# Final layer's tail: residual loaded per unit, units finished in a new order, the last full unit split into two parts

A Trainium2 kernel in raw Bass, reviewed for correctness before it was run.

## The reference

~~~python
import numpy as np
import jax
import jax.numpy as jnp
def _softmax(x, axis=-1):
    return jax.nn.softmax(x, axis=axis)
def _gelu(x):
    return jax.nn.gelu(x, approximate=True)
def _silu(x):
    return jax.nn.silu(x)
def _sigmoid(x):
    return jax.nn.sigmoid(x)
def _layernorm(x, axis=-1, eps=1e-05):
    m = jnp.mean(x, axis=axis, keepdims=True)
    v = jnp.var(x, axis=axis, keepdims=True)
    return (x - m) / jnp.sqrt(v + eps)
def _scatter_add(tgt, idx, src, axis=0):
    return tgt.at[idx].add(src)
def _segment_sum(src, seg, n):
    return jax.ops.segment_sum(src, seg, n)
kernel_name = 'mk_gnn_preln_d1_gnn_r32_9c816e'
def setup_inputs(seed: int=0):
    np.random.seed(seed)
    _w = jnp.asarray
    def _rec_inputs():
        import jax
        import jax.numpy as jnp
        _gk = jax.random.key(seed)
        x = -0.0003713 + 1 * jax.random.normal(jax.random.fold_in(_gk, 1), (3125, 128), jnp.float32)
        _s = jax.random.randint(jax.random.fold_in(_gk, 2), (50000,), 0, 3125, jnp.int32)
        _d = jax.random.randint(jax.random.fold_in(_gk, 3), (50000,), 0, 3125, jnp.int32)
        _loop = jnp.arange(3125, dtype=jnp.int32)
        src = jnp.concatenate([_s, _d, _loop])
        dst = jnp.concatenate([_d, _s, _loop])
        _o = jnp.argsort(dst, stable=True)
        src = src[_o]
        dst = dst[_o]
        edge_attr_16 = jax.random.uniform(jax.random.fold_in(_gk, 11), (103125, 16), jnp.float32, 0.0, 1)
        return (x, src, dst, edge_attr_16)
    x, src, dst, edge_attr_16 = _rec_inputs()
    def _L0_gnn_setup():
        import jax, jax.numpy as jnp
        import numpy as np
        N_NODES = 3125
        N_EDGES = 50000
        EMB = 128
        EDGE_F = 16
        BN_EPS = 1e-05
        def _gin_conv(x, src, dst, edge_attr, w1, b1, bn_w, bn_b, w2, b2, ew, eb):
            edge_emb = edge_attr @ ew.T + eb
            n = x.shape[0]
            agg_x = jax.ops.segment_sum(x[src], dst, num_segments=n) + x
            agg_e = jax.ops.segment_sum(edge_emb, dst, num_segments=n) + eb
            h = jnp.concatenate([agg_x, agg_e], axis=1)
            h = h @ w1.T + b1
            mean = jnp.mean(h, axis=0)
            var = jnp.mean((h - mean) ** 2, axis=0)
            h = (h - mean) * jax.lax.rsqrt(var + BN_EPS) * bn_w + bn_b
            h = jax.nn.relu(h)
            return h @ w2.T + b2
        key = jax.random.key(seed)
        ks = jax.random.split(key, 12)
        s = 0.05
        x = jax.random.normal(ks[0], (N_NODES, EMB), jnp.float32)
        edge_attr = jax.random.uniform(ks[1], (N_EDGES, EDGE_F), jnp.float32)
        edge_index = jax.random.randint(ks[2], (2, N_EDGES), 0, N_NODES, jnp.int32)
        W1 = jax.random.normal(ks[3], (5, 2 * EMB, 2 * EMB), jnp.float32) * s
        B1 = jax.random.normal(ks[4], (5, 2 * EMB), jnp.float32) * s
        BNW = jax.random.uniform(ks[5], (5, 2 * EMB), jnp.float32, 0.5, 1.5)
        BNB = jax.random.normal(ks[6], (5, 2 * EMB), jnp.float32) * s
        W2 = jax.random.normal(ks[7], (5, EMB, 2 * EMB), jnp.float32) * s
        B2 = jax.random.normal(ks[8], (5, EMB), jnp.float32) * s
        EW = jax.random.normal(ks[9], (5, EMB, EDGE_F), jnp.float32) * s
        EB = jax.random.normal(ks[10], (5, EMB), jnp.float32) * s
        return {'x': x, 'edge_attr': edge_attr, 'W1': W1, 'B1': B1, 'BNW': BNW, 'BNB': BNB, 'W2': W2, 'B2': B2, 'EW': EW, 'EB': EB, 'edge_index': edge_index}
    _L0_gnn_all = _L0_gnn_setup()
    _L0_gnn_in = {k: v for k, v in _L0_gnn_all.items() if k in ('W1', 'B1', 'BNW', 'BNB', 'W2', 'B2', 'EW', 'EB')}
    del _L0_gnn_all
    return {'x': x, 'src': src, 'dst': dst, 'edge_attr_16': edge_attr_16, 'L0_gnn_W1': _L0_gnn_in['W1'], 'L0_gnn_B1': _L0_gnn_in['B1'], 'L0_gnn_BNW': _L0_gnn_in['BNW'], 'L0_gnn_BNB': _L0_gnn_in['BNB'], 'L0_gnn_W2': _L0_gnn_in['W2'], 'L0_gnn_B2': _L0_gnn_in['B2'], 'L0_gnn_EW': _L0_gnn_in['EW'], 'L0_gnn_EB': _L0_gnn_in['EB']}
def reference(x, src, dst, edge_attr_16, L0_gnn_W1, L0_gnn_B1, L0_gnn_BNW, L0_gnn_BNB, L0_gnn_W2, L0_gnn_B2, L0_gnn_EW, L0_gnn_EB):
    import jax
    import jax.numpy as jnp
    def _L0_gnn_ref(x, edge_attr, W1, B1, BNW, BNB, W2, B2, EW, EB, edge_index):
        import jax, jax.numpy as jnp
        import numpy as np
        N_NODES = 3125
        N_EDGES = 50000
        EMB = 128
        EDGE_F = 16
        BN_EPS = 1e-05
        def _gin_conv(x, src, dst, edge_attr, w1, b1, bn_w, bn_b, w2, b2, ew, eb):
            edge_emb = edge_attr @ ew.T + eb
            n = x.shape[0]
            agg_x = jax.ops.segment_sum(x[src], dst, num_segments=n) + x
            agg_e = jax.ops.segment_sum(edge_emb, dst, num_segments=n) + eb
            h = jnp.concatenate([agg_x, agg_e], axis=1)
            h = h @ w1.T + b1
            mean = jnp.mean(h, axis=0)
            var = jnp.mean((h - mean) ** 2, axis=0)
            h = (h - mean) * jax.lax.rsqrt(var + BN_EPS) * bn_w + bn_b
            h = jax.nn.relu(h)
            return h @ w2.T + b2
        src, dst = (edge_index[0], edge_index[1])
        h = x
        for l in range(5):
            h = _gin_conv(h, src, dst, edge_attr, W1[l], B1[l], BNW[l], BNB[l], W2[l], B2[l], EW[l], EB[l])
            if l < 4:
                h = jax.nn.relu(h)
        return h
    edge_index = jnp.stack([src, dst])
    h = jnp.maximum(_layernorm(x, axis=-1), 0.0)
    x = x + _L0_gnn_ref(h, edge_attr_16, L0_gnn_W1, L0_gnn_B1, L0_gnn_BNW, L0_gnn_BNB, L0_gnn_W2, L0_gnn_B2, L0_gnn_EW, L0_gnn_EB, edge_index)
    return x
_drawn_inputs = setup_inputs
def setup_inputs(seed=0):
    import zlib
    import numpy as np
    out = dict(_drawn_inputs(seed))
    spreads = {}
    factors = {}
    for name, (base, spread) in spreads.items():
        noise = np.random.default_rng([zlib.crc32(name.encode()), seed]).standard_normal(out[name].shape)
        drawn = base * np.exp(spread * noise) if base else spread * noise
        out[name] = jnp.asarray(drawn.astype(out[name].dtype))
    for name, factor in factors.items():
        out[name] = (out[name] * factor).astype(out[name].dtype)
    return out
~~~

## The kernel before

This version passed the check below.

Parts that the change does not touch are left out, as marked.

~~~python
import concourse.bass as bass
from concourse import mybir
from contextlib import ExitStack
P = 128
N_NODES, D = 3125, 128
N_EDGES, EDGE_F = 103125, 16
HID = 2 * D
LAYERS = 5
EPS = 1e-5
NODE_TILES = -(-N_NODES // P)
LAST_ROWS = N_NODES - (NODE_TILES - 1) * P
REC = 1 + EDGE_F
GW = 3
SG = 6
SC = SG * GW
COLS = 25 * 7 * SC
STRIPS = COLS // SC
GROUPS = COLS // GW
CHUNKS = 7
CW = COLS // CHUNKS
CSTRIPS = CW // SC
WIN_G = P
WIN = 2 * P
STEP = 8
AW = NODE_TILES * GW
AP = AW + 1
SLOTS = 2
DST_SLOTS = 2
CNT_BANKS = 3
FIRSTS = -(-N_EDGES // WIN) - 1
LIN = (FIRSTS + 1) * WIN
PAIRS = LIN + WIN
FAR = 1 << 20
STRIPS0, GB = 10, 126
BLOCK0 = STRIPS0 * SG
BLOCKS = 1 + -(-(GROUPS - BLOCK0) // GB)
KEYG = BLOCK0 + (BLOCKS - 1) * GB
CHUNK_GROUPS = GROUPS // CHUNKS
OV = 2
KEYS = KEYG + OV * CHUNKS
ROW_TILES = 33
RUN = 11
TILES = ROW_TILES * NODE_TILES
STEPS = -(-(-(-N_EDGES // P)) // RUN)
DW = 40
LEAD = 6
ATTR_PARTS = ((0, 2), (2, 4), (4, 9), (9, 16), (16, 25))
DST_ROWS = (13, 12)
ORDER = -(-N_EDGES // P)
SELF_TILE = TILES
BATCH = 5
PAD_TILES = TILES + NODE_TILES
BATCHES = PAD_TILES // BATCH
UNITS = -(-NODE_TILES // 4)
UW = 4 * P
TERMS = 6
SK = TERMS * REC
PIECES = 2
UPPER = 64
LW = 504
WIDTHS = [min(LW, N_NODES - c * LW) for c in range(CHUNKS)]
WARM_START, WARM_TAIL = 45, 4
LATE = 4
HALVES = [(c, h) for c in range(LATE) for h in range(2)] + [(c, h) for h in range(2) for c in range(LATE, CHUNKS)]
EVICTED = 2 * LATE + 1
FIRST_UNITS = 4
ACT_RELUS, DVE_RELUS = 12, 2
LN_SCALE = 1024.0
TOP = 2.0 ** 14
ALU = mybir.AluOpType
ACT = mybir.ActivationFunctionType
F32, BF16, FP16, I32 = mybir.dt.float32, mybir.dt.bfloat16, mybir.dt.float16, mybir.dt.int32
AX = mybir.AxisListType
W1A, W2T, B1, BNW, BNB, B2 = 0, 256, 512, 514, 516, 518
WP_COLS = 646
W1B, EWB = 0, 256
MP_COLS = 256 + SK
PLUS1, S_A, S_B, M_A, M_B, EPSC, ZERO, LAST, STACK = 0, 1, 2, 3, 4, 5, 6, 7, 8
C_COLS = STACK + SK
ds = bass.ds
STAGE, DST_AT, TAB_AT, X_AT, ATTR_AT = 616, 1640, 1706, 1772, 2028
SUMS_AT, SQUARES_AT, SHIFT_AT, NORM_AT = 7, 20, 34, 36
BOUNDS_TILE = 14
PICK_AT, OV_KEYS_AT, CHECK_AT = 32, 45, 74
PAIR = 2
OV_AT = (56, 60, 74, 98, 124, 148, 170)
SPARE_ROWS, LO_AT = 6, 2250
# ... lines 88 to 131 left out
def gin_program(nc, x, first, dst_lin, pair_lin, order, dst_win, src, dst, attr, consts, wpack, mpack, out, rest_dram, starts, picks):
    assert COLS % CHUNKS == 0 and CW % SC == 0 and CHUNKS % 2 == 1 and UNITS % 2 == 1
    assert SG * AW <= 512 and PAD_TILES % BATCH == 0 and TILES * P >= N_EDGES and STEPS * RUN <= TILES
    with ExitStack() as whole:
        def sem(name):
            return whole.enter_context(nc.semaphore(name))
        def sb(ctx, name, shape, dt):
            return ctx.enter_context(nc.sbuf_tensor(name, shape, dt))
        banks = [whole.enter_context(nc.psum_tensor(f"bank{i}", [P, 512], F32)) for i in range(8)]
# ... lines 141 to 173 left out
        w2_scaled = sem("w2_scaled")
        def edge_weight_product(pe, bank):
            return nc.tensor.matmul(bank[0:SK, 0:HID], mp[:, EWB:EWB + SK], mp[:, W1B:W1B + HID], start=True, stop=True,
                                    skip_group_check=True)
        def edge_weight_pieces(V, steps, mt, bank):
            m_a, m_b = cst[0:SK, M_A:M_A + 1], cst[0:SK, M_B:M_B + 1]
            steps.then(V.tensor_copy(m6[:, :], bank[0:SK, 0:HID]))
# ... lines 181 to 186 left out
        def bound_parts(V, steps, uw, ab, ub):
# ... lines 188 to 192 left out
            V.tensor_tensor(parts, parts, ub.unsqueeze(2).to_broadcast([P, 2, D]), ALU.mult).then_inc(uw_done, 1)
        def bounds(pe, l, ones, uw, bank):
            pe.wait_ge(uw_done, l + 1)
            for h in range(2):
                last = nc.tensor.matmul(bank[:, 0:D], ones, uw[:, h * P:(h + 1) * P], start=(h == 0), stop=(h == 1))
            last.then_inc(bound, 1)
        def scale_of_bound(V, dve, steps, row, bank, l):
            steps.then(absolute(V, row[:, 0, :], wp[:, B2:B2 + D]))
            dve.wait_ge(bound, l + 1)
# ... lines 202 to 210 left out
        def scale_back(V, steps, row):
            steps.then(V.tensor_scalar(row[:, 3, :], row[:, 2, :], 1.0 / TOP, None, ALU.mult))
            steps.then(V.tensor_tensor(row[:, 1, :], row[:, 3, :], ident[:, :], ALU.mult))
            V.tensor_reduce(inv[:, 0:1], row[:, 1, :], AX.X, ALU.add).then_inc(w2_scaled, 1)
        with ExitStack() as ctx:
            key_a = sb(ctx, "key_a", [P, KEYS, 2], BF16)
# ... lines 217 to 363 left out
            def equal(out, values, key, n, j):
                pairs = values[:, 0:n].rearrange("p (c t) -> p c t", t=2)
                return nc.vector.tensor_tensor(out.rearrange("p (j c t) -> p j c t", j=j, t=2),
                                               pairs.unsqueeze(1).to_broadcast([P, j, n // 2, 2]),
                                               key.unsqueeze(2).to_broadcast([P, j, n // 2, 2]), ALU.is_equal)
            def agg0_products(k, c, bank, stop):
                for s in pieces_of(k):
                    last = nc.tensor.matmul(bank[:, 0:CW], hp[:, k, s, :], adj[:, k, ds(c * CW, CW)],
# ... lines 372 to 381 left out
            with nc.Block() as block:
                @block.sync
                def _(sp):
                    sp.dma_start(first_i, first.partition_broadcast(P)).then_inc(s_first, 16)
                    at = 0
                    for h in range(2):
# ... lines 388 to 404 left out
                    sp.dma_start(x_st[0:LAST_ROWS, NODE_TILES - 1, :],
                                 x[(NODE_TILES - 1) * P:N_NODES, :]).then_inc(s_x, 16)
                    for m in range(3, len(ATTR_PARTS)):
                        attr_rows(m)
# ... lines 409 to 427 left out
                    for c in range(CHUNKS):
# ... lines 429 to 431 left out
                        sp.dma_start(adj[UPPER:UPPER + LAST_ROWS, NODE_TILES - 1, c * CW:(c + 1) * CW],
                                     adj[0:LAST_ROWS, NODE_TILES - 1, c * CW:(c + 1) * CW]).then_inc(s_copy, 16)
                    sp.wait_ge(s_copy, 16 * CHUNKS)
                @block.gpsimd
                def _(pool):
                    nc.gpsimd.iota(thr[:, 0:1], [[0, 1]], base=0, channel_multiplier=GW,
                                   allow_small_or_imprecise_dtypes=True)
# ... lines 439 to 450 left out
                    nc.gpsimd.iota(iota_d, [[1, DW]], base=0, channel_multiplier=0,
                                   allow_small_or_imprecise_dtypes=True).then_inc(s_iota, 1)
                    pool.wait_ge(s_ident0, 1)
                    nc.gpsimd.affine_select(out=ident[:, :], in_=ident[:, :], compare_op=ALU.not_equal, fill=1.0,
                                            base=0, pattern=[[-1, P]], channel_multiplier=1).then_inc(s_ident, 1)
                    def rows(b):
                        pool.wait_ge(s_lidx, min(b, 2) + 1)
                        nc.gpsimd.indirect_dma_start(row_st(b), None, dst_lin.rearrange("(r w) -> r w", w=WIN),
                                                     bass.IndirectOffsetOnAxis(row_i[0:in_block(b), b:b + 1], 0)
                                                     ).then_inc(s_row[b], 16)
                    def pairs(b):
                        pool.wait_ge(s_start, b + 1)
                        nc.gpsimd.indirect_dma_start(pair_st(b), None, pair_lin,
                                                     bass.IndirectOffsetOnAxis(start_i[0:in_block(b), b:b + 1], 0)
                                                     ).then_inc(s_pair[b], 16)
                    def overflow_pairs():
                        pool.wait_ge(s_pick, 1)
                        for i in range(OV):
                            nc.gpsimd.indirect_dma_start(ov_pair[:, i * 2 * WIN_G:(i + 1) * 2 * WIN_G], None, pair_lin,
                                                         bass.IndirectOffsetOnAxis(pick_i[:, i:i + 1], 0)
                                                         ).then_inc(s_ovp[i], 16)
                    def low_piece(i):
                        pool.wait_ge(s_hi, i + 1)
                        nc.gpsimd.tensor_tensor(units(hp, i)[:, :, 1, :], units(x_st, i), units(hp, i)[:, :, 0, :],
                                                ALU.subtract).then_inc(hp_done, 1)
                    def add_overflow(c):
                        if c == 0:
                            pool.wait_ge(s_pcol, 16)
                        cols = [pool.value_load(ov_col[0:1, n:n + 1], min_val=c * CW, max_val=(c + 1) * CW - GW)
                                for n in range(c * OV, (c + 1) * OV)]
                        pool.wait_ge(s_ev, max(strip_at((c + 1) * CSTRIPS - 1), overflow_at(c)) + 1)
                        for i, col in enumerate(cols):
                            nc.gpsimd.tensor_tensor(adj[:, :, ds(col, GW)], adj[:, :, ds(col, GW)],
                                                    ov_st[:, i * AW:(i + 1) * AW].rearrange("p (k m) -> p k m", m=GW),
                                                    ALU.add).then_inc(s_ov, 1)
                    nc.gpsimd.iota(tab.rearrange("p k (r q) -> p k r q", r=3), [[P, NODE_TILES], [43, 3], [4, RUN]],
                                   base=-17, channel_multiplier=0,
# ... lines 488 to 497 left out
                    for u in range(STRIPS):
                        if u == PICK_AT:
                            pool.wait_ge(s_step, 3 * SPARE_ROWS)
                            nc.gpsimd.iota(iota_g, [[1, CHUNK_GROUPS]], base=0, channel_multiplier=0,
                                           allow_small_or_imprecise_dtypes=True).then_inc(s_thr, 1)
# ... lines 503 to 508 left out
                        if u == CHECK_AT:
                            pool.wait_ge(s_order, 32)
                            pool.wait_ge(s_step, STEPS)
                            for h in range(2):
                                nc.gpsimd.tensor_tensor(moved[h], order_st(h)[:, 1:], order_st(h)[:, 0:ORDER // 2],
                                                        ALU.subtract).then_inc(s_moved, 1)
                    pool.wait_ge(s_ov, OV * CHUNKS)
                @block.vector
                def _(dve):
                    V = nc.vector
# ... lines 519 to 533 left out
                    def block_starts(b):
# ... lines 535 to 538 left out
                        V.scalar_tensor_tensor(start_i[0:n, b:b + 1], count1[0:n, b:b + 1], float(WIN),
                                               count2[0:n, b:b + 1], ALU.mult, ALU.add).then_inc(s_start, 1)
                    def make_keys(pair, hi, rel, lo, a, firsts):
                        V.tensor_scalar(hi, pair[:, :, 0], 7, 3, ALU.logical_shift_right, ALU.logical_shift_left)
                        for cut, first_dst in firsts:
                            last = V.tensor_scalar(rel[:, cut], pair[:, cut, 1], first_dst, -1.0, ALU.subtract, ALU.max)
                        steps.then(last)
                        V.scalar_tensor_tensor(lo, hi, -float(P // STEP), pair[:, :, 0], ALU.mult, ALU.add).then_inc(s_key, 1)
                        V.scalar_tensor_tensor(a, rel, float(GW), hi, ALU.min, ALU.add).then_inc(s_key, 1)
                    def keys(b):
                        dve.wait_ge(s_pair[b], 16)
                        make_keys(pair_st(b).rearrange("p (e c) -> p e c", c=2), hi_st(b), rel_st(b), lo_st(b), a_st(b),
                                  [(slice(0, WIN_G), thr[0:in_block(b), b:b + 1])])
                    def pick_overfull():
# ... lines 553 to 569 left out
                        V.tensor_scalar(pick_col, pick_j, float(GW), thr[0:CHUNKS, BLOCKS:BLOCKS + 1], ALU.mult,
                                        ALU.add).then_inc(s_pick, 1)
                    def overflow_keys():
                        for i in range(OV):
# ... lines 574 to 609 left out
                    for u in range(STRIPS):
# ... lines 611 to 640 left out
                        if u == NORM_AT + 4 * UNITS + 1:
                            dve.wait_ge(s_hi, UNITS)
                            V.tensor_tensor(half_of(1), x_st[0:LAST_ROWS, NODE_TILES - 1, :], half_of(0),
                                            ALU.subtract).then_inc(hp_done, 1)
                        if u == CHECK_AT + 16:
                            dve.wait_ge(s_chk0, 1)
                            dve.wait_ge(s_off, 4)
                            V.tensor_reduce(bad[:, 6:7], bad[:, 0:6], AX.X, ALU.add).then_inc(s_bad, 1)
                        if u == CHECK_AT + 24:
                            dve.wait_ge(s_all, 1)
# ... lines 651 to 662 left out
                def _(pe):
                    def transpose_keys(bank, at, st, n):
                        return nc.tensor.matmul(bank[:, at:at + n], st, ident[0:n, 0:n], start=(at == 0), stop=True,
                                                skip_group_check=True)
                    def transposes(b):
# ... lines 668 to 678 left out
                        last.then_inc(s_tr, 1)
                    def counts(n, batch, first, tiles, own=None):
                        pe.wait_ge(s_oh, batch + 1)
                        if n >= CNT_BANKS:
# ... lines 683 to 730 left out
                    for u in range(STRIPS):
# ... lines 732 to 760 left out
                        for c, k in agg0_steps(u):
                            if k == 0:
                                pe.wait_ge(s_ov, OV * (c + 1))
                                pe.wait_ge(hp_done, UNITS)
                                if c >= 2:
                                    pe.wait_ge(s_agg0_ev, c - 1)
# ... lines 767 to 787 left out
                def _(act):
# ... lines 789 to 804 left out
                    def high_piece(i):
                        act.wait_ge(s_y, min(4 * i + 4, NODE_TILES))
                        nc.scalar.activation(units(hp, i)[:, :, 0, :], units(x_st, i), ACT.Copy).then_inc(s_hi, 1)
                    def chunk_out(c):
# ... lines 809 to 927 left out
            GCHAIN = 3
            with nc.If(general > 0):
                with nc.Block() as block:
                    @block.sync
                    def _(sp):
# ... lines 933 to 946 left out
                        last_rest = rest_dram[:, (NODE_TILES - 1) * COLS:NODE_TILES * COLS]
                        sp.dma_start(last_rest[UPPER:UPPER + LAST_ROWS, :], last_rest[0:LAST_ROWS, :]).then_inc(s_gcopy, 16)
                        sp.wait_ge(s_gcopy, 16)
                        sp.dma_start(adj[UPPER:UPPER + LAST_ROWS, NODE_TILES - 1, :],
                                     adj[0:LAST_ROWS, NODE_TILES - 1, :]).then_inc(s_gcopy, 16)
                        sp.wait_ge(s_gcopy, 32)
                        with sp.Fori(0, CHUNKS) as c:
# ... lines 954 to 956 left out
                    @block.gpsimd
                    def _(pool):
                        nc.gpsimd.memset(g_zero, 0.0)
                        nc.gpsimd.iota(g_first, [[GW, SG]], base=0, channel_multiplier=0,
# ... lines 961 to 964 left out
                    def _(dve):
                        V = nc.vector
                        dve.wait_ge(s_gset, 1)
                        with dve.Fori(0, STRIPS) as u:
                            with dve.Fori(0, BATCHES) as t:
# ... lines 970 to 989 left out
                                dve.wait_ge(s_gcnt, u * BATCHES + t + 1)
                            V.tensor_scalar(g_first, g_first, float(SC), None, ALU.add).then_inc(s_gnext, 1)
                            dve.wait_ge(s_gev, u + 1)
                            for g in range(SG):
# ... lines 994 to 1068 left out
        with ExitStack() as ctx:
# ... lines 1070 to 1072 left out
            row = sb(ctx, "bound_row", [P, 4, D], F32)
            ones = sb(ctx, "ones2", [P, P], F32)
            stats = sb(ctx, "bn_stats", [P, 2, CHUNKS * 6], F32)
            small = sb(ctx, "bn_small", [P, 28], F32)
            mv = small[:, 0:4].rearrange("p (h s) -> p h s", h=2)
            ab = small[:, 4:8]
            sd, rstd, scale, ub = (small[:, a:a + 2] for a in range(8, 16, 2))
            means, ms, shift = (small[:, a:a + 4].rearrange("p (h s) -> p h s", h=2) for a in range(16, 28, 4))
            x_res = hp_t[:, 0:2 * NODE_TILES * D].bitcast(F32).rearrange("p (k f) -> p k f", k=NODE_TILES)
            agg_ps, edge_ps, bound_ps = (banks[3], banks[0]), banks[1], banks[2]
            w2_ps = banks[0:FIRST_UNITS]
            w1_ps = [banks[4:6], banks[6:8]]
            def w1_bank(c, h):
                if (c, h) == (CHUNKS - 1, 1):
                    return w1_ps[0][0][:, P:P + WIDTHS[c]]
                return w1_ps[c % 2][h][:, 0:WIDTHS[c]]
            def columns(c):
                return slice(c * LW, c * LW + WIDTHS[c])
            l_x = sem("residual_loaded")
            rest_loaded = sem("count_rest_loaded")
            rest_free = sem("count_rest_buffer_free")
            ones_done = sem("ones_made")
            agg_done = sem("agg_done")
            agg_ev = sem("agg_evacuated")
            w1_done = sem("w1_done")
            h1_ev = sem("h1_evacuated")
            st_done = sem("bn_stats_done")
            mv_done = sem("bn_moments_done")
            sd_done = sem("bn_deviation_done")
            dve_relu_done = sem("dve_relu_done")
            bn_c = sem("bn_chain")
            bn_ready = sem("bn_ready")
            relu_done = sem("relu_done")
            w2_done = sem("w2_done")
            t_done = sem("bias_added")
            hi_done = sem("high_piece_done")
            xb_done = sem("residual_with_bias")
            o_done = sem("out_added")
            o_st = sem("out_stored")
            BN_STEPS = 8
            RELU_WAITS = (
# ... lines 1114 to 1121 left out
            WSTEPS = 16
            def tiles_of(u):
                return 1 if u == UNITS - 1 else 4
            def rows_of(u):
                return LAST_ROWS if u == UNITS - 1 else P
            def unit_view(half, u):
                k, r = tiles_of(u), rows_of(u)
                if u == UNITS - 1:
                    return tail[0:r, half * D:(half + 1) * D].rearrange("p (k f) -> p k f", k=k)
                return h1[0:r, half, u * UW:u * UW + k * P].rearrange("p (k f) -> p k f", k=k)
            def w2_view(u):
                k, r = tiles_of(u), rows_of(u)
                return w2_ps[u % FIRST_UNITS][0:r, 0:k * P].rearrange("p (k f) -> p k f", k=k)
# ... lines 1135 to 1139 left out
            def later(l):
                return not (isinstance(l, int) and l == 0)
            with nc.Block() as block:
                @block.sync
                def _(sp):
                    def load_layer(l):
                        sp.wait_ge(hp_done, (l + 1) * UNITS)
                        sp.dma_start(mp, mpack[ds(l, 1)].rearrange("a p c -> (a p) c")).then_inc(l_mp, 16)
                        sp.dma_start(wp[:, :], wpack[ds(l, 1)].rearrange("a p c -> (a p) c")).then_inc(l_wp, 16)
                        with sp.If(general > 0):
                            for c, w in enumerate(WIDTHS):
                                with sp.Fori(0, NODE_TILES) as k:
                                    sp.wait_ge(rest_free, ((l - 1) * CHUNKS + c) * NODE_TILES + k + 1)
                                    sp.dma_start(rest_view(c, w), rest_dram[:, ds(k * COLS + c * LW, w)]
                                                 ).then_inc(rest_loaded, 16)
                    with sp.Fori(1, LAYERS) as l:
                        load_layer(l)
                    sp.wait_ge(agg_done, (LAYERS - 1) * CHUNKS)
                    sp.dma_start(x_res[:, 0:NODE_TILES - 1, :],
                                 x[0:(NODE_TILES - 1) * P, :].rearrange("(k p) f -> p k f", p=P)).then_inc(l_x, 16)
                    sp.dma_start(x_res[0:LAST_ROWS, NODE_TILES - 1, :],
                                 x[(NODE_TILES - 1) * P:N_NODES, :]).then_inc(l_x, 16)
                    for u in range(UNITS):
                        sp.wait_ge(o_done, u + 1)
                        if u < UNITS - 1:
                            sp.dma_start(out[u * UW:(u + 1) * UW, :].rearrange("(k p) f -> p k f", p=P),
                                         unit_view(1, u)).then_inc(o_st, 16)
                        else:
                            sp.dma_start(out[u * UW:N_NODES, :], tail[0:LAST_ROWS, D:2 * D]).then_inc(o_st, 16)
                    sp.wait_ge(o_st, 16 * UNITS)
                @block.tensor
                def _(pe):
                    def aggregate(l, c, b):
                        n, w = (l - 1) * CHUNKS + c, WIDTHS[c]
                        if c < 2:
                            pe.wait_ge(t_done, (l - 1) * UNITS + FIRST_UNITS + c)
                        else:
                            pe.wait_ge(agg_ev, n - 1)
                        def products(k, stop):
                            for s in pieces_of(k):
                                last = nc.tensor.matmul(agg_ps[b][:, 0:w], hp[:, k, s, :], adj[:, k, c * LW:c * LW + w],
                                                        start=(k == 0 and s == 0), stop=stop and s == pieces_of(k)[-1])
                            return last
                        for k in range(NODE_TILES - 1):
                            if c == 0 and k % 4 == 0:
                                pe.wait_ge(hp_done, l * UNITS + k // 4 + 1)
                            products(k, False)
                        if c == 0:
                            pe.wait_ge(hp_done, (l + 1) * UNITS)
                        with pe.If(general > 0):
                            for k in range(NODE_TILES):
# ... lines 1191 to 1198 left out
                    def hidden(l, c, halves=(0, 1)):
# ... lines 1200 to 1202 left out
                        for h in halves:
                            if (c, h) == (CHUNKS - 1, 1):
                                pe.wait_ge(st_done, l * len(HALVES) + half_at(c, 0) + 1)
                            elif c >= 2:
                                pe.wait_ge(h1_ev, l * EVICTED + 2 * (c - 2) + h + 1)
                            nc.tensor.matmul(w1_bank(c, h), m6[:, h * P:(h + 1) * P], s6[:, columns(c)],
                                             start=True, stop=False)
                        if later(l):
                            pe.wait_ge(agg_ev, (l - 1) * CHUNKS + c + 1)
                        for h in halves:
                            nc.tensor.matmul(w1_bank(c, h), wp[:, W1A + h * P:W1A + (h + 1) * P], sums_of(c),
                                             start=False, stop=True).then_inc(w1_done, 1)
                    def late_halves(l):
                        for c in range(LATE, CHUNKS):
                            hidden(l, c, (1,))
                    def edge_weights(l):
                        pe.wait_ge(l_mp, (l + 1) * 16)
                        edge_weight_product(pe, edge_ps).then_inc(m_ps, 1)
                    def relus_wait(l, u, h):
                        act_n, dve_n = RELU_WAITS[u][h]
                        if act_n:
                            pe.wait_ge(relu_done, l * ACT_RELUS + act_n)
                        if dve_n:
                            pe.wait_ge(dve_relu_done, l * DVE_RELUS + dve_n)
                    def project(l, u, h):
                        relus_wait(l, u, h)
                        r = rows_of(u)
                        for j in range(tiles_of(u)):
                            a = u * UW + j * P
                            last = nc.tensor.matmul(w2_ps[u % FIRST_UNITS][0:r, j * P:(j + 1) * P], h1[:, h, a:a + r],
                                                    wp[:, W2T + h * P:W2T + (h + 1) * P], start=(h == 0 and j == 0),
                                                    stop=(h == 1), skip_group_check=True)
                        return last
                    def projections(l, final):
                        if not final:
                            pe.wait_ge(w2_scaled, l + 1)
                        for u in range(FIRST_UNITS):
                            project(l, u, 0)
                        for u in range(FIRST_UNITS):
                            project(l, u, 1).then_inc(w2_done, 1)
                        for u in range(FIRST_UNITS, UNITS):
                            if final:
                                pe.wait_ge(o_done, u - FIRST_UNITS + 1)
                            else:
                                pe.wait_ge(t_done, l * UNITS + u - FIRST_UNITS + 1)
                            project(l, u, 0)
                            project(l, u, 1).then_inc(w2_done, 1)
                    def layer(l, final):
                        aggregate(l, 0, 0)
                        edge_weights(l)
                        aggregate(l, 1, 1)
                        hidden(l, 0)
                        aggregate(l, 2, 0)
                        hidden(l, 1)
                        if not final:
                            bounds(pe, l, ones[:, :], uw[:, :], bound_ps)
                        for c in range(3, CHUNKS):
                            aggregate(l, c, c % 2)
                            hidden(l, c - 1, (0, 1) if c - 1 < LATE else (0,))
                        hidden(l, CHUNKS - 1, (0,))
                        late_halves(l)
                        projections(l, final)
                    pe.wait_ge(ones_done, 1)
                    pe.sem_inc(rest_free, 1)
# ... lines 1267 to 1274 left out
                def _(act):
# ... lines 1276 to 1279 left out
                    def evac_h1(l, c, h):
                        act.wait_ge(st_done, l * len(HALVES) + half_at(c, h) + 1)
                        nc.scalar.activation(h1[:, h, columns(c)], w1_bank(c, h), ACT.Identity,
                                             bias=wp[:, B1 + h:B1 + h + 1]).then_inc(h1_ev, 1)
# ... lines 1284 to 1296 left out
                    def high_piece(l, u):
                        act.wait_ge(t_done, l * UNITS + u + 1)
                        nc.scalar.activation(hp_view(u, 0), unit_view(0, u), ACT.Relu).then_inc(hi_done, 1)
                    def normalise(l, final):
                        deviation(l, 0)
                        act.wait_ge(bn_ready, 2 * l + 1)
# ... lines 1303 to 1319 left out
                        if not final:
                            for u in range(2, UNITS):
                                high_piece(l, u)
                    def layer(l, final):
                        act.wait_ge(l_wp, (l + 1) * 16)
                        evac_agg(l, 0, 0)
                        for c in range(1, CHUNKS):
                            evac_agg(l, c, c % 2)
                            evac_early(l, c - 1)
                        normalise(l, final)
                    for c in range(CHUNKS):
                        evac_early(0, c)
                    normalise(0, False)
                    for l in range(1, LAYERS - 1):
                        layer(l, False)
                    layer(LAYERS - 1, True)
                @block.gpsimd
                def _(pool):
                    nc.gpsimd.memset(ones[:, :], 1.0).then_inc(ones_done, 1)
                    pool.wait_ge(l_wp, 16 * LAYERS)
                    pool.wait_ge(l_x, 32)
                    for u in range(UNITS):
                        k, r = tiles_of(u), rows_of(u)
                        v = x_res[0:r, 4 * u:4 * u + k, :]
                        nc.gpsimd.tensor_tensor(v, v, wp[0:r, B2:B2 + D].unsqueeze(1).to_broadcast([r, k, D]),
                                                ALU.add).then_inc(xb_done, 1)
                @block.vector
                def _(dve):
                    V = nc.vector
                    def weights(l, final):
                        steps = Steps(dve, w_chain, (l - 1) * WSTEPS)
                        dve.wait_ge(l_wp, (l + 1) * 16)
                        w1 = wp[:, W1A:W1A + HID]
                        V.tensor_scalar(w1, w1, inv[:, 0:1], None, ALU.mult).then_inc(w1_scaled, 1)
                        dve.wait_ge(m_ps, l + 1)
                        edge_weight_pieces(V, steps, mt, edge_ps)
                        if final:
                            return steps
                        bound_parts(V, steps, uw[:, :], ab, ub)
                        return steps
                    def statistics(l, c, h):
                        dve.wait_ge(w1_done, l * len(HALVES) + half_at(c, h) + 1)
                        V.bn_stats(stats[:, h, ds(c * 6, 6)], w1_bank(c, h)).then_inc(st_done, 1)
                    def bn(l, h, steps):
                        one = slice(h, h + 1)
                        dve.wait_ge(st_done, l * len(HALVES) + half_at(CHUNKS - 1, h) + 1)
                        V.bn_aggr(mv[:, h, :], stats[:, h, :]).then_inc(mv_done, 1)
                        dve.wait_ge(mv_done, 2 * l + h + 1)
# ... lines 1368 to 1379 left out
                    def normalise(l):
# ... lines 1381 to 1383 left out
                            for c in range(LATE, CHUNKS):
                                statistics(l, c, h)
                            bn(l, h, steps)
                        dve.wait_ge(bn_ready, 2 * l + 2)
                        dve.wait_ge(h1_ev, (l + 1) * EVICTED)
                        relu(l, 1, UW, 2 * UW, steps)
                        relu(l, 0, 4 * UW, (LATE + 1) * LW, steps)
                        assert steps.n == BN_STEPS
                    def add_bias(l, u):
                        k, r = tiles_of(u), rows_of(u)
                        dve.wait_ge(w2_done, l * UNITS + u + 1)
                        V.tensor_tensor(unit_view(0, u), w2_view(u),
                                        wp[0:r, B2:B2 + D].unsqueeze(1).to_broadcast([r, k, D]), ALU.add).then_inc(t_done, 1)
                    def low_piece(l, u):
                        dve.wait_ge(hi_done, l * UNITS + u + 1)
                        low = hp_view(u, 1) if u < UNITS - 1 else half_of(1).unsqueeze(1)
                        V.scalar_tensor_tensor(low, unit_view(0, u), 0.0, hp_view(u, 0), ALU.max,
                                               ALU.subtract).then_inc(hp_done, 1)
                    def residual(l, u):
                        k, r = tiles_of(u), rows_of(u)
                        dve.wait_ge(w2_done, l * UNITS + u + 1)
                        dve.wait_ge(xb_done, u + 1)
                        V.tensor_tensor(unit_view(1, u), w2_view(u), x_res[0:r, 4 * u:4 * u + k, :],
                                        ALU.add).then_inc(o_done, 1)
                    def layer(l, final):
                        if later(l):
                            steps = weights(l, final)
                        for c in range(LATE):
                            for h in range(2):
                                statistics(l, c, h)
                            if not later(l) or final:
                                continue
                            if c == 1:
                                scale_of_bound(V, dve, steps, row, bound_ps, l)
                            if c == 2:
                                scale_weights(V, steps, row)
                            if c == 3:
                                scale_back(V, steps, row)
                                assert steps.n == WSTEPS
                        normalise(l)
                        if final:
                            for u in range(UNITS):
                                residual(l, u)
                            return
                        for u in range(UNITS + 1):
                            if u < UNITS:
                                add_bias(l, u)
                            if u >= 1:
                                low_piece(l, u - 1)
                    layer(0, False)
                    for l in range(1, LAYERS - 1):
                        layer(l, False)
                    layer(LAYERS - 1, True)
def kernel(x, src, dst, edge_attr_16, L0_gnn_W1, L0_gnn_B1, L0_gnn_BNW, L0_gnn_BNB, L0_gnn_W2, L0_gnn_B2,
           L0_gnn_EW, L0_gnn_EB):
    import numpy as np
    import concourse.bacc as bacc
    from concourse.bass_utils import run_bass_kernel_spmd
    def by_tile(a, fill, own=None):
        a = np.asarray(a)
        pad = np.full((PAD_TILES * P,) + a.shape[1:], fill, a.dtype)
# ... lines 1445 to 1494 left out
    ins = [nc.dram_tensor(n, a.shape, mybir.dt.from_np(a.dtype), kind="ExternalInput").ap() for n, a in arrays.items()]
    out = nc.dram_tensor("out", (N_NODES, D), F32, kind="ExternalOutput").ap()
    def scratch(name, shape, dt):
        return nc.dram_tensor(name, shape, dt, kind="Internal").ap()
# ... lines 1499 to 1503 left out
~~~

## The change

The change shortens the end of the last layer. The residual `x` is loaded unit by unit, each load on its own semaphore, so the bias add on GpSimd can start as soon as the first unit lands. The final layer works through a list `PARTS` that takes the short 53-row unit before the last full one. That full unit is split into two halves, so the last projection, add and store are smaller and overlap better. Earlier layers keep their order and their unit-sized steps.

~~~diff
--- before.py
+++ after.py
@@ -51,8 +51,11 @@
 BATCH = 5
 PAD_TILES = TILES + NODE_TILES
 BATCHES = PAD_TILES // BATCH
 UNITS = -(-NODE_TILES // 4)
+LAST_ORDER = list(range(UNITS - 2)) + [UNITS - 1, UNITS - 2]
+PARTS = [(u, 4 * u, min(4 * u + 4, NODE_TILES)) for u in LAST_ORDER[:-1]]
+PARTS += [(UNITS - 2, 4 * UNITS - 8, 4 * UNITS - 6), (UNITS - 2, 4 * UNITS - 6, 4 * UNITS - 4)]
 UW = 4 * P
 TERMS = 6
 SK = TERMS * REC
 PIECES = 2
@@ -1087,9 +1090,9 @@
                     return w1_ps[0][0][:, P:P + WIDTHS[c]]
                 return w1_ps[c % 2][h][:, 0:WIDTHS[c]]
             def columns(c):
                 return slice(c * LW, c * LW + WIDTHS[c])
-            l_x = sem("residual_loaded")
+            l_x = [sem(f"residual{u}_loaded") for u in range(UNITS)]
             rest_loaded = sem("count_rest_loaded")
             rest_free = sem("count_rest_buffer_free")
             ones_done = sem("ones_made")
             agg_done = sem("agg_done")
@@ -1154,20 +1157,22 @@
                                                  ).then_inc(rest_loaded, 16)
                     with sp.Fori(1, LAYERS) as l:
                         load_layer(l)
                     sp.wait_ge(agg_done, (LAYERS - 1) * CHUNKS)
-                    sp.dma_start(x_res[:, 0:NODE_TILES - 1, :],
-                                 x[0:(NODE_TILES - 1) * P, :].rearrange("(k p) f -> p k f", p=P)).then_inc(l_x, 16)
-                    sp.dma_start(x_res[0:LAST_ROWS, NODE_TILES - 1, :],
-                                 x[(NODE_TILES - 1) * P:N_NODES, :]).then_inc(l_x, 16)
-                    for u in range(UNITS):
-                        sp.wait_ge(o_done, u + 1)
+                    for u in LAST_ORDER:
                         if u < UNITS - 1:
-                            sp.dma_start(out[u * UW:(u + 1) * UW, :].rearrange("(k p) f -> p k f", p=P),
-                                         unit_view(1, u)).then_inc(o_st, 16)
+                            sp.dma_start(x_res[:, 4 * u:4 * u + 4, :],
+                                         x[u * UW:(u + 1) * UW, :].rearrange("(k p) f -> p k f", p=P)).then_inc(l_x[u], 16)
+                        else:
+                            sp.dma_start(x_res[0:LAST_ROWS, 4 * u, :], x[u * UW:N_NODES, :]).then_inc(l_x[u], 16)
+                    for n, (u, a, b) in enumerate(PARTS):
+                        sp.wait_ge(o_done, n + 1)
+                        if u < UNITS - 1:
+                            sp.dma_start(out[a * P:b * P, :].rearrange("(k p) f -> p k f", p=P),
+                                         h1[:, 1, a * P:b * P].rearrange("p (k f) -> p k f", f=D)).then_inc(o_st, 16)
                         else:
                             sp.dma_start(out[u * UW:N_NODES, :], tail[0:LAST_ROWS, D:2 * D]).then_inc(o_st, 16)
-                    sp.wait_ge(o_st, 16 * UNITS)
+                    sp.wait_ge(o_st, 16 * len(PARTS))
                 @block.tensor
                 def _(pe):
                     def aggregate(l, c, b):
                         n, w = (l - 1) * CHUNKS + c, WIDTHS[c]
@@ -1223,29 +1228,34 @@
                         if act_n:
                             pe.wait_ge(relu_done, l * ACT_RELUS + act_n)
                         if dve_n:
                             pe.wait_ge(dve_relu_done, l * DVE_RELUS + dve_n)
-                    def project(l, u, h):
+                    def project_tiles(l, u, h, bank, first, end):
                         relus_wait(l, u, h)
                         r = rows_of(u)
-                        for j in range(tiles_of(u)):
-                            a = u * UW + j * P
-                            last = nc.tensor.matmul(w2_ps[u % FIRST_UNITS][0:r, j * P:(j + 1) * P], h1[:, h, a:a + r],
+                        for j, k in enumerate(range(first, end)):
+                            last = nc.tensor.matmul(bank[0:r, j * P:(j + 1) * P], h1[:, h, k * P:k * P + r],
                                                     wp[:, W2T + h * P:W2T + (h + 1) * P], start=(h == 0 and j == 0),
                                                     stop=(h == 1), skip_group_check=True)
                         return last
+                    def project(l, u, h):
+                        return project_tiles(l, u, h, w2_ps[u % FIRST_UNITS], 4 * u, 4 * u + tiles_of(u))
                     def projections(l, final):
                         if not final:
                             pe.wait_ge(w2_scaled, l + 1)
                         for u in range(FIRST_UNITS):
                             project(l, u, 0)
                         for u in range(FIRST_UNITS):
                             project(l, u, 1).then_inc(w2_done, 1)
+                        if final:
+                            for n in range(FIRST_UNITS, len(PARTS)):
+                                u, a, b = PARTS[n]
+                                pe.wait_ge(o_done, n - FIRST_UNITS + 1)
+                                project_tiles(l, u, 0, w2_ps[n % FIRST_UNITS], a, b)
+                                project_tiles(l, u, 1, w2_ps[n % FIRST_UNITS], a, b).then_inc(w2_done, 1)
+                            return
                         for u in range(FIRST_UNITS, UNITS):
-                            if final:
-                                pe.wait_ge(o_done, u - FIRST_UNITS + 1)
-                            else:
-                                pe.wait_ge(t_done, l * UNITS + u - FIRST_UNITS + 1)
+                            pe.wait_ge(t_done, l * UNITS + u - FIRST_UNITS + 1)
                             project(l, u, 0)
                             project(l, u, 1).then_inc(w2_done, 1)
                     def layer(l, final):
                         aggregate(l, 0, 0)
@@ -1336,10 +1346,10 @@
                 @block.gpsimd
                 def _(pool):
                     nc.gpsimd.memset(ones[:, :], 1.0).then_inc(ones_done, 1)
                     pool.wait_ge(l_wp, 16 * LAYERS)
-                    pool.wait_ge(l_x, 32)
-                    for u in range(UNITS):
+                    for u in LAST_ORDER:
+                        pool.wait_ge(l_x[u], 16)
                         k, r = tiles_of(u), rows_of(u)
                         v = x_res[0:r, 4 * u:4 * u + k, :]
                         nc.gpsimd.tensor_tensor(v, v, wp[0:r, B2:B2 + D].unsqueeze(1).to_broadcast([r, k, D]),
                                                 ALU.add).then_inc(xb_done, 1)
@@ -1398,14 +1408,15 @@
                         dve.wait_ge(hi_done, l * UNITS + u + 1)
                         low = hp_view(u, 1) if u < UNITS - 1 else half_of(1).unsqueeze(1)
                         V.scalar_tensor_tensor(low, unit_view(0, u), 0.0, hp_view(u, 0), ALU.max,
                                                ALU.subtract).then_inc(hp_done, 1)
-                    def residual(l, u):
-                        k, r = tiles_of(u), rows_of(u)
-                        dve.wait_ge(w2_done, l * UNITS + u + 1)
-                        dve.wait_ge(xb_done, u + 1)
-                        V.tensor_tensor(unit_view(1, u), w2_view(u), x_res[0:r, 4 * u:4 * u + k, :],
-                                        ALU.add).then_inc(o_done, 1)
+                    def residual(l, n):
+                        u, a, b = PARTS[n]
+                        r, part = rows_of(u), slice(a - 4 * u, b - 4 * u)
+                        dve.wait_ge(w2_done, l * UNITS + n + 1)
+                        dve.wait_ge(xb_done, min(n + 1, UNITS))
+                        done = w2_ps[n % FIRST_UNITS][0:r, 0:(b - a) * P].rearrange("p (k f) -> p k f", f=P)
+                        V.tensor_tensor(unit_view(1, u)[:, part, :], done, x_res[0:r, a:b, :], ALU.add).then_inc(o_done, 1)
                     def layer(l, final):
                         if later(l):
                             steps = weights(l, final)
                         for c in range(LATE):
@@ -1421,10 +1432,10 @@
                                 scale_back(V, steps, row)
                                 assert steps.n == WSTEPS
                         normalise(l)
                         if final:
-                            for u in range(UNITS):
-                                residual(l, u)
+                            for n in range(len(PARTS)):
+                                residual(l, n)
                             return
                         for u in range(UNITS + 1):
                             if u < UNITS:
                                 add_bias(l, u)
~~~

## The check

The check is the build for the chip, then a run in the instruction-level simulator with its race detector on. The run must end, and the outputs must be finite and agree with the reference within bounds. The ways it can end:

A. it passes
B. a data race: two accesses to the same memory (SBUF, PSUM or DRAM) that nothing orders, a PSUM bank conflict among them
C. a semaphore race: a wait that different increments can meet, or an increment or clear that is not ordered with a wait and can change what the wait sees
D. deadlock or hang: instructions wait on each other for ever, whether the build finds the cycle, the simulator stops, or the run times out
E. NaN or inf turns up in an output or on the way
F. wrong values: finite, but they differ from the reference by more than the check allows
G. a read of memory that was never written or still holds another tile's data, or an access out of bounds
H. the build refuses the kernel: no space, an operand or instruction that the hardware rules do not allow, or a check of the builder such as low-precision accumulation
I. the chip stops the program with an error

## The review, before the run

**The lists with numbers.** `NODE_TILES` is 25, `UNITS` is 7 and `LAST_ROWS` is 53. `LAST_ORDER` is 0,1,2,3,4,6,5. `PARTS` is (0,0,4), (1,4,8), (2,8,12), (3,12,16), (4,16,20), (6,24,25), (5,20,22), (5,22,24). Every tile from 0 to 24 appears exactly once, in eight parts.

**Residual load into `x_res`.** This buffer lies over `hp_t`, which the PE reads while aggregating. The loads stay behind `sp.wait_ge(agg_done, (LAYERS - 1) * CHUNKS)`, that is 28, so all aggregation reads are over. Each unit has one DMA on its own `l_x[u]`, and Pool waits 16 on it, so no partial count from another DMA can satisfy the wait. For unit 6 the slice is `x_res[0:LAST_ROWS, 4 * u, :]`, tile 24, which matches what Pool and Vector read. Pool's `l_wp` wait is unchanged.

**`xb_done`.** Pool increments once per unit in `LAST_ORDER`. Part 5 (unit 6) waits 6, and unit 6 is sixth in that order. Parts 6 and 7 (unit 5) wait `min(n + 1, UNITS)` = 7, and unit 5 is seventh.

**`w2_done`.** Layers 0 to 3 give 28. The final layer gives four increments from `project(l, u, 1)` and four from the new loop. `residual` waits `l * UNITS + n + 1`, which is 29 to 36. Nothing uses this semaphore in a later layer, so eight increments instead of seven do no harm.

**PSUM banks.** Parts 4 to 7 reuse banks 0 to 3. The PE waits `o_done` for 1 to 4 before writing, and the Vector add of part n-4 read exactly that bank. `residual` reads `w2_ps[n % FIRST_UNITS]`, the same bank the PE filled, from column 0. Unit 6 now lands in bank 1 and the halves of unit 5 in banks 2 and 3, consistently on both sides.

**Accumulation bits.** `j` restarts at 0 for each part, so `start=(h == 0 and j == 0)` holds on the first matmul in each bank. The PSUM page of the Trainium skill says that such a matmul clears the bits of the whole bank on the quadrants written. The second tile therefore overwrites, and the `h == 1` pass accumulates. All columns that Vector reads are written.

**`h1` as output staging.** Vector writes `unit_view(1, u)[:, part, :]` over half 1, which the PE has been reading as the stationary operand. Part 6 writes columns 2560–2815 while the PE may still read columns 2816–3071 for part 7, so the two are disjoint. Each part's own reads end before its `w2_done`. Unit 6 goes to the separate `tail`.

**Stores.** SP waits `o_done >= n + 1` in the same part order. `h1[:, 1, a * P:b * P]` matches the Vector output, and DRAM rows `a * P:b * P` match the tiles. The last wait is 16 × 8 = 128, all stores together.

**Cycles.** SP issues every load before its first wait on `o_done`. Of the residual adds, PE part n (from part 4 on) waits only for that of part n-4. No loop of waits is found.

**Shapes and build.** `(b - a) * P` splits into 4, 1 or 2 tiles, and the `tail` slice is 0:1. Six more semaphores are allocated; the full count is not visible, but the visible ones leave room under the 256 on the core, of which some are reserved.

**Least trusted place.** `relus_wait` uses `RELU_WAITS[u][h]`, whose entries are not shown. Unit 6 is now projected before unit 5. If its row left out waits because unit 5 had already made them, the PE could read columns 3072–3124 before ScalarE's relu of chunk 6. The table is indexed by unit and half, and its eight hidden lines fit seven rows and a closing bracket. The thresholds are cumulative, so a row stating its own need is safe in any order. Full rows are the likely reading.

**Numerics.** The same products and additions occur in the same order per element.

Chances: A 0.90, B 0.04, C 0.01, D 0.01, E 0.005, F 0.015, G 0.005, H 0.01, I 0.005.

Forecast: A

## The result

The version passed the check.

## An earlier try

An earlier version of this change failed with a data race:

~~~text
PsumBankConflict: PSUM bank conflict (core 0): DVE READ(bank1) and the earlier PE WRITE(bank1) both use PSUM bank 1, partitions 0-31, and nothing orders them: the earlier instruction is PE instruction #4348 and engine DVE is only synchronized with PE instructions through #4346. Two engines may not access one 2048-byte PSUM bank within the same 32-partition quadrant at the same time, reads included and whether or not their bytes overlap (here partitions 0-127 on PE and 0-127 on DVE): the bank is one single-ported RAM per partition and the hardware does not arbitrate. On trn2 the NEFF runs to completion and NRT reports TRAINIUM_NC_ERROR_TYPE_PSUM_COLLISION (NRT_EXEC_COMPLETED_WITH_ERR, code 1004), a colliding read can return corrupted data and a colliding Activation or DVE write is mostly dropped; measured for every pairing of a PE write, an Activation read or write and a DVE read or write in one block, clean across quadrants and across banks. Order the two with a semaphore wait, or put them on different banks. (neuron-cc's scheduler fences such pairs, in a pass concourse does not run; Tile serializes the accesses to each PSUM bank.)
[cut]
~~~

From that version to this one:

~~~diff
--- before.py
+++ after.py
@@ -1101,19 +1101,18 @@
             h1_ev = sem("h1_evacuated")
             st_done = sem("bn_stats_done")
             mv_done = sem("bn_moments_done")
             sd_done = sem("bn_deviation_done")
             dve_relu_done = sem("dve_relu_done")
             bn_c = sem("bn_chain")
             bn_ready = sem("bn_ready")
             relu_done = sem("relu_done")
             w2_done = sem("w2_done")
-            half_done = sem("last_unit_first_half_done")
             t_done = sem("bias_added")
             hi_done = sem("high_piece_done")
             xb_done = sem("residual_with_bias")
             o_done = sem("out_added")
             o_st = sem("out_stored")
             BN_STEPS = 8
             RELU_WAITS = (
                 ((1, 0), (5, 0)),
                 ((2, 0), (0, 1)),
@@ -1224,43 +1223,41 @@
                     def edge_weights(l):
                         pe.wait_ge(l_mp, (l + 1) * 16)
                         edge_weight_product(pe, edge_ps).then_inc(m_ps, 1)
                     def relus_wait(l, u, h):
                         act_n, dve_n = RELU_WAITS[u][h]
                         if act_n:
                             pe.wait_ge(relu_done, l * ACT_RELUS + act_n)
                         if dve_n:
                             pe.wait_ge(dve_relu_done, l * DVE_RELUS + dve_n)
-                    def project(l, u, h, tiles=None):
+                    def project_tiles(l, u, h, bank, first, end):
                         relus_wait(l, u, h)
                         r = rows_of(u)
-                        for j in tiles or range(tiles_of(u)):
-                            a = u * UW + j * P
-                            last = nc.tensor.matmul(w2_ps[u % FIRST_UNITS][0:r, j * P:(j + 1) * P], h1[:, h, a:a + r],
+                        for j, k in enumerate(range(first, end)):
+                            last = nc.tensor.matmul(bank[0:r, j * P:(j + 1) * P], h1[:, h, k * P:k * P + r],
                                                     wp[:, W2T + h * P:W2T + (h + 1) * P], start=(h == 0 and j == 0),
                                                     stop=(h == 1), skip_group_check=True)
                         return last
+                    def project(l, u, h):
+                        return project_tiles(l, u, h, w2_ps[u % FIRST_UNITS], 4 * u, 4 * u + tiles_of(u))
                     def projections(l, final):
                         if not final:
                             pe.wait_ge(w2_scaled, l + 1)
                         for u in range(FIRST_UNITS):
                             project(l, u, 0)
                         for u in range(FIRST_UNITS):
                             project(l, u, 1).then_inc(w2_done, 1)
                         if final:
-                            for u in LAST_ORDER[FIRST_UNITS:-1]:
-                                pe.wait_ge(o_done, u - FIRST_UNITS + 1)
-                                project(l, u, 0)
-                                project(l, u, 1).then_inc(w2_done, 1)
-                            u = LAST_ORDER[-1]
-                            project(l, u, 0)
-                            project(l, u, 1, (0, 1)).then_inc(half_done, 1)
-                            project(l, u, 1, (2, 3)).then_inc(w2_done, 1)
+                            for n in range(FIRST_UNITS, len(PARTS)):
+                                u, a, b = PARTS[n]
+                                pe.wait_ge(o_done, n - FIRST_UNITS + 1)
+                                project_tiles(l, u, 0, w2_ps[n % FIRST_UNITS], a, b)
+                                project_tiles(l, u, 1, w2_ps[n % FIRST_UNITS], a, b).then_inc(w2_done, 1)
                             return
                         for u in range(FIRST_UNITS, UNITS):
                             pe.wait_ge(t_done, l * UNITS + u - FIRST_UNITS + 1)
                             project(l, u, 0)
                             project(l, u, 1).then_inc(w2_done, 1)
                     def layer(l, final):
                         aggregate(l, 0, 0)
                         edge_weights(l)
                         aggregate(l, 1, 1)
@@ -1409,25 +1406,22 @@
                                         wp[0:r, B2:B2 + D].unsqueeze(1).to_broadcast([r, k, D]), ALU.add).then_inc(t_done, 1)
                     def low_piece(l, u):
                         dve.wait_ge(hi_done, l * UNITS + u + 1)
                         low = hp_view(u, 1) if u < UNITS - 1 else half_of(1).unsqueeze(1)
                         V.scalar_tensor_tensor(low, unit_view(0, u), 0.0, hp_view(u, 0), ALU.max,
                                                ALU.subtract).then_inc(hp_done, 1)
                     def residual(l, n):
                         u, a, b = PARTS[n]
                         r, part = rows_of(u), slice(a - 4 * u, b - 4 * u)
-                        if n == UNITS - 1:
-                            dve.wait_ge(half_done, 1)
-                        else:
-                            dve.wait_ge(w2_done, l * UNITS + min(n + 1, UNITS))
+                        dve.wait_ge(w2_done, l * UNITS + n + 1)
                         dve.wait_ge(xb_done, min(n + 1, UNITS))
-                        V.tensor_tensor(unit_view(1, u)[:, part, :], w2_view(u)[:, part, :], x_res[0:r, a:b, :],
-                                        ALU.add).then_inc(o_done, 1)
+                        done = w2_ps[n % FIRST_UNITS][0:r, 0:(b - a) * P].rearrange("p (k f) -> p k f", f=P)
+                        V.tensor_tensor(unit_view(1, u)[:, part, :], done, x_res[0:r, a:b, :], ALU.add).then_inc(o_done, 1)
                     def layer(l, final):
                         if later(l):
                             steps = weights(l, final)
                         for c in range(LATE):
                             for h in range(2):
                                 statistics(l, c, h)
                             if not later(l) or final:
                                 continue
                             if c == 1:
~~~

## Which parts matter

Each of these was run through the same check:

- the change without its part at lines 1402 to 1426 (from `def residual(l, u):`) of the kernel before: failed with a data race ("RaceCondition: Single-core race (core 0) / READ(h_pieces) without proper synchronization with prior op WRITE(h_pieces) that updates residual5_loaded to 16, but this READ only waited on residual5_loaded >= 0. The prior op is SDMA packets on HWDGE queue of SP (qSPDynamicHW) engines 0,1,2,3,4,5,6,7,8,9,10,11,12,13,14,15 (#48 on engine 0). / Prior Instruction I-5538 :  SP DMACopy out=[dt.float32@h_pieces_set+2560:[[3200, 128], [128, 4], [1, 128]]] in=[dt.float32@x_set+327680:[[128, 128], [16384, 4], [1, 128]]] queue=qSPDynamicHW mode=Copy oob_is_err=True cce")

## Why

The riskiest place is the bank that Vector reads while the PE is still projecting. `PARTS` has eight entries, and the PE and Vector both choose the bank by part number: `w2_ps[n % FIRST_UNITS]` (for parts 0 to 3 the PE writes `w2_ps[u % FIRST_UNITS]`, with u equal to n). Parts 4 to 7 use banks 0, 1, 2 and 3. The two halves of unit 5, parts 6 and 7, therefore sit in banks 2 and 3. Vector can read bank 2 while the PE fills bank 3.

The earlier try shows what breaks without this. It kept both halves in `w2_ps[u % FIRST_UNITS]`, and 5 % 4 is bank 1. It released the first half with `project(l, u, 1, (0, 1)).then_inc(half_done, 1)` and then wrote tiles 2 and 3 to the same bank. The columns were disjoint, but the tool refused it: "DVE READ(bank1) and the earlier PE WRITE(bank1) both use PSUM bank 1". It also says the clash holds "whether or not their bytes overlap". The reported gap, PE instruction #4348 against a synchronisation through #4346, fits the two matmuls issued after `half_done`.

Reuse of the banks is ordered by `pe.wait_ge(o_done, n - FIRST_UNITS + 1)`. For n = 4 to 7 it waits 1 to 4, so the add of part n-4, the last reader of that bank, has finished. In the other direction, `dve.wait_ge(w2_done, l * UNITS + n + 1)` runs from 29 to 36. Four earlier layers give 28 increments and the final layer gives eight, so each value marks exactly one part complete.

The second risk is the new order of the residual. Pool counts `xb_done` in `LAST_ORDER`: unit 6 is the sixth increment and unit 5 the seventh. Part 5 (unit 6) waits 6, and parts 6 and 7 (unit 5) wait `min(n + 1, UNITS)`, which is 7.

The run with the old `residual` put back decides this one. At its call with 5 that function waits `xb_done` for 6, which now means unit 6, and reads tiles 20 to 23 of `x_res`. The report names that region: `h_pieces_set+2560` is tile 20 times 128, four tiles wide, and the read "only waited on residual5_loaded >= 0". That old function would also have taken unit 5 from bank 1, where unit 6 now lands, but the run stopped at the race first.

Each load has its own semaphore, and Pool waits `pool.wait_ge(l_x[u], 16)` before its add. One shared semaphore with rising thresholds could have been met by increments from several loads; that was not run. The loads cannot overtake the aggregation that reads the same memory, because `sp.wait_ge(agg_done, (LAYERS - 1) * CHUNKS)` comes first.

Half 1 of `h1` is both stationary operand and output staging. Part 6's add writes columns 2560–2815, after its `w2_done` shows the PE has read them. The PE's remaining reads for part 7 are columns 2816–3071. SP stores in part order behind `o_done >= n + 1`, and its last wait is 16 × 8 = 128.

The values stay right because `j` restarts at 0 in each part. Every bank thus gets its `start=(h == 0 and j == 0)` on its first matmul, and the h = 1 pass adds to it. Starting `j` at the tile's place in the unit would have left part 7 without a start flag; that was not run.

The `RELU_WAITS` rows for units 5 and 6 are not printed. The clean pass with the race detector on shows that the waits suffice in the new order, but not whether each row stands alone. No run shows whether the tail became shorter.

## On a chip

The PSUM page of the Trainium skill says that two engines on one bank and quadrant at the same time make the run end with status 1004 and can corrupt data; this version keeps concurrent PE writes and Vector reads on different banks. No run shown was on a chip, so its timing and any gain from the new order remain open.

## The review in hindsight

The forecast was right. The deciding steps were the `xb_done` count, which put unit 5 at the seventh increment, and the line placing "the halves of unit 5 in banks 2 and 3, consistently on both sides". The first is what the run with the old `residual` failed on, and the second is what the earlier try lacked.

One real gap remains in the PSUM paragraph. It argued reuse against part n-4 but did not say why the two halves need separate banks at all: Vector reads part 6 while the PE writes part 7. Disjoint columns in one bank would have failed, and the review should have closed that case in words.

It named `RELU_WAITS` as the least trusted place, which was reasonable with unit 6 moved ahead of unit 5. The pass closes that doubt for this order.

## What to carry to other kernels

When a unit of PSUM work is split so that one engine can start on the first half, give the halves different banks. A semaphore that only releases the first half still leaves the reader against the later writes to the same bank and quadrants, even on disjoint columns. When the order of units changes, recount every semaphore that is counted by position, and check that producer and consumer follow the same order; here Pool counts seven units and Vector eight parts, so the wait is `min(n + 1, UNITS)`.
